# A change to a kernel

A Trainium2 kernel in raw Bass. Each change is traced through the code before it is run; then its result is given, and at the end why.

## The inputs

From the reference program:

~~~python
kernel_name = 'mk_prb_d4_jaxref_r8_d00b11'
~~~

The reference program's inputs, by name, type and shape:

~~~text
L0_attn_x: float32 [1, 1024, 256]
L0_attn_Wqd: float32 [256, 64]
L0_attn_Wqu: float32 [64, 256]
L0_attn_Wqr: float32 [64, 1024]
L0_attn_Wkvd: float32 [256, 64]
L0_attn_Wku: float32 [64, 256]
L0_attn_Wvu: float32 [64, 256]
L0_attn_Wkr: float32 [256, 64]
L0_attn_Wo: float32 [256, 256]
L0_ffn_W_gate: float32 [16, 256]
L0_ffn_W_qkv: float32 [768, 256]
L1_attn_Ws: float32 [256, 32]
L1_attn_Wa: float32 [256, 32]
L1_attn_Wo: float32 [256, 256]
L1_attn_bo: float32 [256]
L1_ffn_SU_ug: float32 [256]
L1_ffn_SU_dp: float32 [1024]
L1_ffn_Wscale_ug: float32 [2048]
L1_ffn_Wscale_dp: float32 [256]
L1_ffn_W_up: float32 [1024, 256]
L1_ffn_W_gate: float32 [1024, 256]
L1_ffn_W_down: float32 [256, 1024]
L2_attn_w_qkv: float32 [768, 256]
L2_attn_w_out: float32 [256, 256]
L2_ffn_gate_w: float32 [8, 256]
L2_ffn_w_gate: float32 [8, 128, 256]
L2_ffn_w_up: float32 [8, 128, 256]
L2_ffn_w_down: float32 [8, 256, 128]
L2_ffn_sh_gate: float32 [256, 256]
L2_ffn_sh_up: float32 [256, 256]
L2_ffn_sh_down: float32 [256, 256]
L2_ffn_se_gate_w: float32 [1, 256]
L3_attn_Wq: float32 [256, 256]
L3_attn_bq: float32 [256]
L3_attn_Wk: float32 [256, 256]
L3_attn_bk: float32 [256]
L3_attn_Wv: float32 [256, 256]
L3_attn_bv: float32 [256]
L3_attn_Wg: float32 [256, 256]
L3_attn_bg: float32 [256]
L3_ffn_w1: float32 [704, 256]
L3_ffn_w2: float32 [704, 256]
L3_ffn_w3: float32 [256, 704]
~~~

## The kernel

This version passes the check below. Parts that the changes do not touch are left out, as marked.

~~~python
from contextlib import ExitStack
import numpy as np
import concourse.bass as bass
from concourse import mybir
F32, F32R, BF16 = mybir.dt.float32, mybir.dt.float32r, mybir.dt.bfloat16
ALU = mybir.AluOpType
ACT = mybir.ActivationFunctionType
AX = mybir.AxisListType.X
P = 128
T, D = 1024, 256
NT, DC = T // P, D // P
HALF = 512
H, HD, RD, LAT = 16, 16, 64, 64
GH = 4
NG = H // GH
HV, VW = HD + 1, 32
RANK = 32
INTER, E, F3 = 1024, 8, 704
FC = INTER // P
# ... lines 20 to 22 left out
Q_PARTS = (0, 0, 0, 1, 1, 2)
K_PARTS = (0, 1, 2, 0, 1, 0)
STACK = len(Q_PARTS) * HD
# ... lines 26 to 48 left out
def is_mla(i):
    return i < 2 * NG and i % 2 == 0
def is_shared(i):
    return i < 2 * NG and i % 2 == 1
# ... lines 53 to 60 stand in the diff
        products += [("rope", ROPE_AT[i, kt], k) for k in range(4)]
    if (i, kt) == (2 * NG - 1, 1):
        products += [("wdn", u) for u in range(FC // 2)]
    return products
def max_window(i, first):
    if i == 1:
        return [(0, kt) for kt in range(KEY_KT, max_end(1))]
# ... lines 68 to 74 left out
        if (i, kt) in window:
# ... lines 76 to 80 left out
    through, n = {}, 0
    for name, count in names:
        n += count
        through[name] = n
    return through
def build(nc, ins, out):
    with ExitStack() as ctx:
# ... lines 88 to 94 left out
        def sem(name):
            return ctx.enter_context(nc.semaphore(name))
# ... lines 97 to 99 left out
        xn = sb("xn", [P, NT, D])
        xnT = sb("xnT", [P, DC, T])
        fT = sb("fT", [P, DC, T])
# ... lines 103 to 105 left out
        Kg = sb("Kg", [P, T], BF16)
# ... lines 107 to 109 left out
        OT = sb("OT", [P, T])
        WA = sb("WA", [P, 7186])
        WB = sb("WB", [P, 4352])
        identf = sb("identf", [P, P])
# ... lines 114 to 121 left out
        ln = sb("ln", [P, 5, NT])
# ... lines 123 to 133 left out
        gam = sb("gam", [P, 12])
# ... lines 135 to 139 left out
        Q1, K1 = over("OT", "Q1", [P, T]), over("Ks", "K1", [P, T])
        up_high, up_low = over("Vh", "up_high", [P, DC, INTER]), over("WB", "up_low", [P, DC, INTER])
        gt_high, gt_low = over("xn", "gt_high", [P, DC, INTER]), over("Ks", "gt_low", [P, DC, INTER], 4 * T)
        xh_high, xh_low = over("xnT", "xh_high", [P, DC, T]), over("fT", "xh_low", [P, DC, T])
# ... lines 144 to 157 left out
        psA = ctx.enter_context(nc.psum_tensor("psA", [P, 2, 2 * HALF], F32))
        psD = ctx.enter_context(nc.psum_tensor("psD", [P, 2, HALF], F32))
        psO = ctx.enter_context(nc.psum_tensor("psO", [P, 2 * HALF], F32))
# ... lines 161 to 174 left out
        w_o0, w_g0, w_qkv0 = part(DC, D), part(DC, H), part(DC, 3 * D)
# ... lines 176 to 185 left out
        w_up, w_dn, ws_dp = part(DC, INTER), part(FC, D), part(D)
        part = carve(Ks[:, 4 * T:])
        w_gt, h256, w_o1, w_sa = part(DC, INTER), part(DC, D), part(DC, D), part(DC, 2 * RANK)
# ... lines 189 to 199 left out
        qk1 = gate[0:2 * RANK, 0, :]
# ... lines 201 to 206 left out
        def split_place(u):
            if u < 2:
                b = (Pr[:, 6 * T:6 * T + 3 * HALF], WA[:, w_qkv0_at:w_qkv0_at + 3 * HALF])[u]
                return (slot(Pr, 2), xnT[:, 1, :])[u], b.bitcast(BF16).rearrange("p (s t) -> p s t", s=3)
            b = 2560 * (u % 3)
            return (Pr[:, b:b + T],
                    Pr[:, b + T:b + 2560].bitcast(BF16).rearrange("p (s t) -> p s t", s=3))
# ... lines 214 to 263 left out
        def maxima(i):
            return i + 1 if i < 2 * NG else (2 * NG + 1 if i == "L1" else i + 2)
        def maxima_of(i):
            return 2 * NG + 1 if i == "L1" else maxima(i)
# ... lines 268 to 274 stand in the diff
            + [("xnT2", DC), ("qk2", 4), ("v2", 2), ("cT", 1)]
            + [(f"att{i}", A_GROUP) for i in GROUPS[2]] + [("oT2", DC), ("gate2", E + DC)]
# ... lines 277 to 284 stand in the diff
                    if nxt is not None and kt == max_end(nxt):
                        names.append((f"mrow{nxt}", 1))
                    g, units = beside(groups, i, kt)
                    for item in beside_products(i, kt):
                        names.append(("".join(map(str, item[:2])), 1))
                    names.append((f"max{g} at {i}.{kt}", len(units)))
                    if kt == 1 and i - 1 in groups:
# ... lines 292 to 298 stand in the diff
        PRE0 = [("lat",), ("kr",), ("nope", 0), ("rope", 0), ("nope", 2), ("rope", 1), ("gq", 0)]
        among = {4: ("qr2",), 23: ("router",), 26: ("v0",), 33: ("nope", 1), 36: ("nope", 3)}
        for k, item in enumerate(first_max):
# ... lines 302 to 304 left out
        DU = numbered(
# ... lines 306 to 312 left out
        def d_place(n):
            banks = [psD[:, 0, :], psD[:, 1, :], psO[:, 0:HALF], psO[:, HALF:2 * HALF]]
            for first, last in WIDE:
                if first < n <= last:
                    k = (n - first - 1) % 4
                    return banks[k], n - 4 if n - 4 > first else (first if k < 2 else 0)
# ... lines 319 to 321 left out
        x_in = [sem(f"x_in{u}") for u in range(NT // 2)]
        consts_in, w0_in, w1_in, w2_in, w3_in, moe_in, w1b_in, w3m_in = (
# ... lines 324 to 330 stand in the diff
        ed_cut, ed_split, hid2_cut, hid2_split = (sem(n) for n in ("ed_cut", "ed_split", "hid2_cut", "hid2_split"))
        x2_cut, x2_split, piece_cut, piece_split = (sem(n) for n in ("x2_cut", "x2_split", "piece_cut", "piece_split"))
        dn_cut, dn_split, hid1_cut, hid1_split = (sem(n) for n in ("dn_cut", "dn_split", "hid1_cut", "hid1_split"))
        parts1_ready, xh_split = sem("parts1_ready"), sem("xh_split")
        up_cut, gt_cut, xh_cut, low1_ready = sem("up_cut"), sem("gt_cut"), sem("xh_cut"), sem("low1_ready")
        ident_in, w0b_in = sem("ident_in"), sem("w0b_in")
        dve_step, pool_step = sem("dve_step"), sem("pool_step")
        v_cleared, rotated, zeros_ready = sem("v_cleared"), sem("rotated"), sem("zeros_ready")
        ln_var, ln_std, xn_ready = sem("ln_var"), sem("ln_std"), sem("xn_ready")
        kr_ready, rope_sum, rope_high, rope_low = sem("kr_ready"), sem("rope_sum"), sem("rope_high"), sem("rope_low")
        nope_low, nope_stored, rope_stored = sem("nope_low"), sem("nope_stored"), sem("rope_stored")
        kr_in, kr2_in, kr_sum = sem("kr_in"), sem("kr2_in"), sem("kr_sum")
        rope_placed, first_rest_in, nope_cut = sem("rope_placed"), sem("first_rest_in"), sem("nope_cut")
        first_in = [sem(f"first_in{n}") for n in range(2)]
        spare_ready, first_sum, qr2_ready = sem("spare_ready"), sem("first_sum"), sem("qr2_ready")
        rt_shift, rt_exp, ksel_ready = sem("rt_shift"), sem("rt_exp"), sem("ksel_ready")
        split_done, late_split_done = sem("split_done"), sem("late_split_done")
        split_stored = [sem(f"split_stored{n}") for n in range(3)]
        mla_in, rest_in = ([sem(f"{s}{n}") for n in range(2)] for s in ("mla_in", "rest_in"))
        shared_in = [sem(f"shared_in{n}") for n in range(2)]
        stack_in = [sem(f"stack_in{n}") for n in range(4)]
        max_ready, mrow_in = sem("max_ready"), sem("mrow_in")
        pv_done, masked = sem("pv_done"), sem("masked")
        butterflies, had_ready, ones1_ready = sem("butterflies"), sem("had_ready"), sem("ones1_ready")
        se_args, se_ready, comb_ready, comb_out = (
            sem(n) for n in ("se_args", "se_ready", "comb_ready", "comb_out"))
        comb_in = [sem(f"comb_in{e}") for e in range(E)]
        high3_ready = sem("high3_ready")
        low3_ready, hid_split = sem("low3_ready"), sem("hid_split")
        w3m_cut, w3m_split = sem("w3m_cut"), sem("w3m_split")
        hid_cut = sem("hid_cut")
        gsum_ready, quantised = sem("gsum_ready"), sem("quantised")
        gated, cum_ready, y3_ready, stored = sem("gated"), sem("cum_ready"), sem("y3_ready"), sem("stored")
# ... lines 364 to 368 left out
        def _(sp):
# ... lines 370 to 400 left out
            halves = [slice(half * HALF, (half + 1) * HALF) for half in range(2)]
# ... lines 402 to 549 left out
        def _(pool):
# ... lines 551 to 574 left out
            pool.tensor_tensor(wq_low[:], WA[:, 2 * DC * P:2 * DC * P + 2 * T], wq_high[:],
                               ALU.subtract).then_inc(q_parts_ready, 1)
            pool.wait_ge(kr_ready, 1)
            pool.tensor_tensor(Kr2[0:RD, :], kr, slot(Kr, 0, RD).bitcast(F32), ALU.subtract).then_inc(kr_ready, 1)
            def rope_add(p):
                pool.wait_ge(d_drained, DU[f"rope{p}"])
                v, b = rope_place(p)
                pool.tensor_tensor(v, v, b, ALU.add).then_inc(rope_sum, 1)
            def rope_rest(p):
                pool.wait_ge(rope_high, p + 1)
                v, b = rope_place(p)
                pool.tensor_tensor(v.bitcast(F32R), v, b, ALU.subtract).then_inc(rope_low, 1)
            def nope_rest(u):
                pool.wait_ge(a_drained, A[f"nope{u}"])
                high_part, v = nope_place(u)
                pool.tensor_tensor(v.bitcast(F32R), v, high_part, ALU.subtract).then_inc(nope_low, 1)
# ... lines 591 to 595 left out
            def split_step(u, k, done=split_done):
# ... lines 597 to 603 left out
                else:
                    pool.tensor_tensor(b[:, 2], v, b[:, 1], ALU.subtract).then_inc(done, 1)
# ... lines 606 to 640 left out
                            pool.wait_ge(w1_in, 16 * N_W1)
                        for step in steps_1[STEPS_AT[kt]:STEPS_AT[kt + 1]]:
                            butterfly(*step)
            pool.wait_ge(w1b_in, 16 * N_W1B)
            link(pool.tensor_scalar(h256[:, 0, :], h256[:, 0, :], su[:, 0:1], None, ALU.mult))
            pool.tensor_scalar(h256[:, 1, :], h256[:, 1, :], su[:, 1:2], None, ALU.mult).then_inc(had_ready, 1)
            for cut, low, w, high_part in ((up_cut, up_low, w_up, up_high), (gt_cut, gt_low, w_gt, gt_high)):
                pool.wait_ge(cut, 1)
                for c in range(DC):
                    pool.tensor_tensor(low[:, c, :], w[:, c, :], high_part[:, c, :], ALU.subtract).then_inc(low1_ready, 1)
            pool.wait_ge(dn_cut, 2)
            pool.tensor_tensor(dn_low[:], w_dn, dn_high[:], ALU.subtract).then_inc(dn_split, 1)
            pool.wait_ge(d_filled, DU["up1"])
            clear_values()
            split(5, A["xnT2"] + 3, done=late_split_done)
            split(6, A["xnT2"] + 4, done=late_split_done)
# ... lines 657 to 666 left out
            for e in range(E):
# ... lines 668 to 670 left out
                pool.wait_ge(a_drained, A["oT2"] + e + 1)
# ... lines 672 to 674 left out
            pool.tensor_tensor(ed_low[:, 0:E // 2], w_ed[:, 0:E // 2], ed_high[0][:], ALU.subtract).then_inc(ed_split, 1)
            pool.wait_ge(w3m_cut, 1)
            pool.tensor_tensor(w3m_low[:], w3m, w3m_high[:], ALU.subtract).then_inc(w3m_split, 1)
            for c in range(DC):
                pool.wait_ge(cum_ready, c + 1)
                pool.wait_ge(d_drained, DU["v3"] + 2 * (c + 1))
                pool.tensor_tensor(slot(Qs, 4 + c), slot(Qs, c), slot(Qs, 6 + c), ALU.mult).then_inc(y3_ready, 1)
        @block.scalar
        def _(act):
            n = [0]
            def take():
                n[0] += 1
                act.wait_ge(a_filled, n[0])
                return psA[:, (n[0] - 1) % 2, :]
            def copy_units(dsts):
# ... lines 690 to 695 stand in the diff
                    act.wait_ge(ln_var, norms[0])
                    s = slice(u * NT // pieces, (u + 1) * NT // pieces)
                    act.activation(ln[:, 1, s], ln[:, 0, s], ACT.Sqrt).then_inc(ln_std, 1)
            norms = [0]
            def value_units():
                for u in range(2):
                    src = take().rearrange("p (j h d) -> p j h d", j=4, h=H)
                    for j in range(4):
                        op = act.activation(Vh_heads(4 * u + j)[:, :, 0:HD], src[:, j], ACT.Copy)
                    op.then_inc(a_drained, 1)
            def attention(groups):
                for i in groups:
                    for kt in range(NT):
                        s = NT * i + kt
# ... lines 710 to 716 stand in the diff
                        q0 = kt * P
                        if kt < NT // 2:
                            for h in range(GH):
                                src = take()
                                act.activation(place[:, h, q0:T], src[:, q0:T], ACT.Exp,
                                               scale=score_scale(i)).then_inc(a_drained, 1)
                        else:
                            for h in range(0, GH, 2):
                                src = take().rearrange("p (h t) -> p h t", h=2)
                                act.activation(place[:, h:h + 2, q0:T], src[:, :, q0 - HALF:HALF], ACT.Exp,
# ... lines 727 to 737 stand in the diff
                    act.dma_start(Qr[MLA_ONE:MLA_ONE + 1, 0:GH * T].bitcast(F32), mrow[:]).then_inc(mrow_in, 16)
                else:
                    o = stack_place(i)
                    act.dma_start(Qs[:].bitcast(BF16)[STACK:STACK + 1, o:o + GH * T], mrowb[:]).then_inc(mrow_in, 16)
            def rope_cut(p):
# ... lines 743 to 751 left out
                act.activation(b.bitcast(F32R), v, ACT.Copy).then_inc(rope_high, 1)
            def nope(u):
# ... lines 754 to 757 left out
                high_part, v = nope_place(u)
                act.activation(v, src, ACT.Copy)
                act.activation(high_part.bitcast(F32R), src, ACT.Copy).then_inc(a_drained, 1)
            def output(i):
                act.wait_ge(pv_done, NT * (i + 1))
                if f"o{i - 1}" in DU:
                    act.wait_ge(d_drained, DU[f"o{i - 1}"])
                if i == GROUPS[2][0]:
                    act.wait_ge(comb_out, 16)
                act.activation(OT[:], psO[:], ACT.Copy).then_inc(o_drained, 1)
# ... lines 768 to 770 left out
            act.activation(wq_high[:], WA[:, 2 * DC * P:2 * DC * P + 2 * T], ACT.Copy).then_inc(wq_high_ready, 1)
            src = take()
            act.activation(lat[:], src, ACT.Copy)
            act.activation(lat_parts[0:LAT, :], src[0:LAT, :], ACT.Copy).then_inc(a_drained, 1)
            src = take()
            act.activation(nope_place(0)[0].bitcast(F32R), src, ACT.Copy).then_inc(nope_cut, 1)
            act.activation(nope_place(0)[1], src, ACT.Copy).then_inc(a_drained, 1)
            act.wait_ge(kr_sum, 1)
            act.activation(slot(Kr, 0, RD), kr, ACT.Copy)
            act.activation(slot(Kr, 1, RD), kr, ACT.Copy).then_inc(kr_ready, 1)
            src = take()
            act.activation(nope_place(2)[0].bitcast(F32R), src, ACT.Copy).then_inc(nope_cut, 1)
            rope_cut(0)
            act.activation(nope_place(2)[1], src, ACT.Copy).then_inc(a_drained, 1)
            rope_cut(1)
            for item in PRE0:
                if item == ("nope", 1) or item == ("nope", 3):
                    nope(item[1])
                elif item[0] == "qr2":
                    act.wait_ge(rope_placed, 2)
                    act.activation(Qr2[0:RD, :], Qr[0:RD, 0:GH * T].bitcast(F32), ACT.Copy).then_inc(qr2_ready, 1)
                elif item[0] == "gq":
                    copy_units([split_place(item[1])[0]])
                elif item[0] == "router":
                    act.activation(rt[:, 0, :], take()[:, 0:NT * H], ACT.Copy).then_inc(a_drained, 1)
# ... lines 796 to 799 left out
            act.activation(rt[:, 2, :], rt[:, 1, :], ACT.Exp).then_inc(rt_exp, 1)
            maxima_row(0)
            act.wait_ge(split_stored[0], 16)
# ... lines 803 to 829 stand in the diff
            for m in range(FC):
                src = take()
                if m >= 2:
                    act.wait_ge(d_drained, DU["pv1"] + 2 * (m - 1))
# ... lines 834 to 837 left out
                else:
                    act.wait_ge(d_filled, DU["pv1"])
                    half = slice(m * FC // 2, (m + 1) * FC // 2)
                    act.activation(dn_high[:, half], w_dn[:, half], ACT.Copy).then_inc(dn_cut, 1)
# ... lines 842 to 865 left out
            act.wait_ge(a_filled, A[f"att{LAST}"])
            for c in range(DC):
                act.activation(x2_high[:, c, :], xnT[:, c, :], ACT.Copy).then_inc(x2_cut, 1)
# ... lines 869 to 871 left out
            for m in range(E + DC):
                src = take()
                if m >= 2:
                    act.wait_ge(d_drained, DU["gsum"] + 2 * (m - 1))
# ... lines 876 to 878 left out
                if m >= DC:
                    act.activation(hid2_high[:, m - DC, :], slot(Qs, m - DC), ACT.Copy).then_inc(hid2_cut, 1)
                if m == E - 1:
                    act.wait_ge(moe_in, 16 * N_MOE)
                    for half in range(2):
                        act.activation(ed_high[half][:], w_ed[:, half * E // 2:(half + 1) * E // 2],
                                       ACT.Copy).then_inc(ed_cut, 1)
            act.wait_ge(w3m_in, 16 * N_W3M)
            act.wait_ge(d_filled, DU["up2"])
            act.activation(w3m_high[:], w3m, ACT.Copy).then_inc(w3m_cut, 1)
            std()
            srcs = []
            for c in range(DC):
                srcs.append(take())
                act.activation(xn_high[:, c, :], srcs[c], ACT.Copy).then_inc(high3_ready, 1)
            for c in range(DC):
                act.activation(xnT[:, c, :], srcs[c], ACT.Copy).then_inc(a_drained, 1)
# ... lines 896 to 902 left out
            def cut(m):
# ... lines 904 to 917 left out
        def _(dve):
            n = [0]
            steps = [0]
            def take():
                n[0] += 1
                dve.wait_ge(d_filled, n[0])
                return d_place(n[0])[0]
# ... lines 925 to 938 left out
            def norm(tiles=(0, NT)):
                js, s = range(*tiles), slice(*tiles)
                for j in js:
                    op = dve.bn_aggr(mv[:, j, :], stat[:, j, :])
                link(op)
                dve.tensor_scalar(ln[:, 0, s], mv[:, s, 1], EPS_LN, None, ALU.add).then_inc(ln_var, 1)
                norms[0] += 1
                dve.wait_ge(ln_std, norms[0])
                link(dve.reciprocal(ln[:, 2, s], ln[:, 1, s]))
                link(dve.tensor_tensor(ln[:, 3, s], ln[:, 0, s], ln[:, 2, s], ALU.mult))
                link(dve.tensor_tensor(ln[:, 3, s], ln[:, 3, s], ln[:, 1, s], ALU.add))
                link(dve.tensor_scalar(ln[:, 3, s], ln[:, 3, s], 0.5, None, ALU.mult))
                link(dve.reciprocal(ln[:, 4, s], ln[:, 3, s]))
                for j in js:
                    dve.tensor_scalar(xn[:, j, :], x[:, j, :], mv[:, j, 0:1], ln[:, 4, j:j + 1],
                                      ALU.subtract, ALU.mult).then_inc(xn_ready, 1)
            norms = [0]
            def rope(p):
# ... lines 957 to 960 left out
                elif p == 5:
                    dve.wait_ge(a_drained, A["gq1"])
                for dst, table in zip(rope_place(p), (cos, sin)):
                    for half in range(2):
                        c = slice(half * HALF, (half + 1) * HALF)
                        dve.tensor_tensor(dst[:, c], take(), table[:, c], ALU.mult).then_inc(d_drained, 1)
# ... lines 967 to 974 left out
            def split(u, filled, rows=P):
# ... lines 976 to 981 left out
                dve.tensor_tensor(b[:, 2], v, b[:, 1], ALU.subtract).then_inc(split_done, 1)
# ... lines 983 to 993 left out
            def maxima_rows(dst, rows):
                if max_n[0] > 1:
                    dve.wait_ge(mrow_in, 16 * (max_n[0] - 1))
                src = take()
# ... lines 998 to 1005 stand in the diff
                    cols = slice(g * GH * HD, (g + 1) * GH * HD)
                    shared = is_shared(i)
                    dst = otmp[:] if shared else xn[:, 4 * b:4 * b + 4, cols].rearrange("p j (h d) -> p j h d", h=GH)
                    dve.tensor_tensor(dst, src[:, :, :, 0:HD], rec[:].unsqueeze(3).broadcast_to([P, 4, GH, HD]),
                                      ALU.mult).then_inc(d_drained, 1)
                    dve.wait_ge(d_drained, n[0])
                    if shared:
                        xs = x[:, 4 * b:4 * b + 4, cols].rearrange("p j (h d) -> p j h d", h=GH)
                        link(dve.tensor_tensor(xs, xs, otmp[:], ALU.add))
                    if i == 2 * NG - 1:
                        stats((4 * b, 4 * b + 4))
# ... lines 1017 to 1025 left out
            def magnitudes():
# ... lines 1027 to 1032 left out
                dve.tensor_reduce(gam[0:last, 3:4], w33[0:last, full, :], AX, ALU.add,
                                  apply_absolute_value=True).then_inc(gsum_ready, 1)
            def attention(groups):
                def maxima_row(i):
                    negated_maxima(GH)
                    maxima_rows(mrow if is_mla(i) else mrowb, GH * NT)
# ... lines 1039 to 1044 stand in the diff
                        if nxt is not None and kt == max_end(nxt):
                            maxima_row(nxt)
                        if (i, kt) == (2 * NG - 1, 1):
# ... lines 1048 to 1055 stand in the diff
                        if (i, kt) in ROPE_AT:
                            rope(ROPE_AT[i, kt])
                        row_maxima(beside(groups, i, kt)[1])
                        if kt == 1 and i - 1 in groups:
# ... lines 1060 to 1068 stand in the diff
                dve.tensor_tensor(xs, xs, src, ALU.add).then_inc(d_drained, 1)
            def gated_up(dst, gate_rows, half, scale=None):
                src = take()
                c = slice(half * HALF, (half + 1) * HALF)
                r = gate_rows.shape[0]
                if scale is None:
# ... lines 1075 to 1089 left out
            def query_latent():
                dve.wait_ge(a_drained, A["lat"])
                dve.tensor_tensor(lat_parts[LAT:P, :], lat[0:LAT, :], lat_parts[0:LAT, :],
                                  ALU.subtract).then_inc(q_parts_ready, 1)
# ... lines 1094 to 1101 left out
            def router():
                logits, shifted = (rt[:, k, :].rearrange("p (j h) -> p j h", h=H) for k in range(2))
                small = rt[:, 3, :].rearrange("p (k j) -> p k j", j=NT)
                dve.wait_ge(a_drained, A["router"])
                link(dve.tensor_reduce(small[:, 0], logits, AX, ALU.max))
                top = small[:, 0].unsqueeze(2).broadcast_to([P, NT, H])
                dve.tensor_tensor(shifted, logits, top, ALU.subtract).then_inc(rt_shift, 1)
# ... lines 1109 to 1112 left out
            def gates():
                e_x, ind = (rt[:, k, :].rearrange("p (j h) -> p j h", h=H) for k in (2, 5))
                small = rt[:, 3, :].rearrange("p (k j) -> p k j", j=NT)
                dve.wait_ge(rt_exp, 1)
                link(dve.tensor_reduce(small[:, 2], e_x, AX, ALU.add))
                link(dve.reciprocal(small[:, 3], small[:, 2]))
                link(dve.tensor_copy(sel[:, :, 0, :], ind))
                link(dve.tensor_tensor(sel[:, :, 1, :], ind, small[:, 3].unsqueeze(2).broadcast_to([P, NT, H]), ALU.mult))
            def selected(j):
                by_dim = lambda v: v.rearrange("p (s d h) -> p s d h", s=2, h=H)
                by_head = lambda v: v.rearrange("p (s h d) -> p s h d", s=2, h=H)
                w = sel[:, j].unsqueeze(3).broadcast_to([P, 2, H, HD])
                dve.tensor_tensor(by_dim(kv_tmp).rearrange("p s d h -> p s h d"), by_head(take()), w,
                                  ALU.mult).then_inc(d_drained, 1)
                dve.wait_ge(d_drained, n[0])
                link(dve.tensor_reduce(kvs[:, j], by_dim(kv_tmp), AX, ALU.add))
# ... lines 1129 to 1143 left out
            for item in PRE0:
# ... lines 1145 to 1149 left out
                    key_rope()
                elif item[0] == "router":
                    router()
# ... lines 1153 to 1162 stand in the diff
                              ALU.subtract).then_inc(parts1_ready, 1)
            for j, part, w in MAX1:
                dve.tensor_reduce(mx[:, j, part, 0:1], take()[:, 0:w], AX, ALU.max).then_inc(d_drained, 1)
            negated_maxima(1)
            maxima_rows(mrow, NT)
            at("mrowL1")
            for c in range(DC):
                dve.wait_ge(xh_cut, c + 1)
                dve.tensor_tensor(xh_low[:, c, :], fT[:, c, :], xh_high[:, c, :], ALU.subtract).then_inc(xh_split, 1)
            dve.wait_ge(w1b_in, 16 * N_W1B)
            for j in range(NT):
                src = take()
                link(dve.reciprocal(rec[:, 0, 0:1], src[:, D:D + 1]))
                dve.scalar_tensor_tensor(x[:, j, :], src[:, 0:D], rec[:, 0, 0:1], x[:, j, :],
                                         ALU.mult, ALU.add).then_inc(d_drained, 1)
# ... lines 1178 to 1180 left out
            def hidden_low(m):
                dve.wait_ge(hid1_cut, m + 1)
                dve.tensor_tensor(hid1_low[:, m, :], slot(Qs, m), hid1_high[:, m, :], ALU.subtract).then_inc(hid1_split, 1)
            for m in range(FC):
                dve.wait_ge(a_drained, A["s1"] + m + 1)
# ... lines 1186 to 1207 left out
            dve.tensor_copy(lr[:, 0, :], take()[:, 0:NT * NR]).then_inc(d_drained, 1)
# ... lines 1209 to 1229 left out
            dve.tensor_copy(gam[:, 4:8], src[:, 0:4]).then_inc(d_drained, 1)
            for c in range(DC):
                dve.wait_ge(x2_cut, c + 1)
                dve.tensor_tensor(x2_low[:, c, :], xnT[:, c, :], x2_high[:, c, :], ALU.subtract).then_inc(x2_split, 1)
# ... lines 1234 to 1263 left out
            dve.tensor_copy(gam[:, 11:12], gam[:, 10:11]).then_inc(quantised, 1)
# ... lines 1265 to 1276 left out
            for c in range(DC):
                dve.wait_ge(a_drained, A["xnT3"] - DC + c + 1)
                dve.tensor_tensor(xn_low[:, c, :], xnT[:, c, :], xn_high[:, c, :], ALU.subtract).then_inc(low3_ready, 1)
            for c in range(DC):
                dve.wait_ge(a_drained, A["xnT3"] + c + 1)
# ... lines 1282 to 1287 left out
            for c in range(DC):
                dve.wait_ge(a_drained, A["k3"] + c + 1)
# ... lines 1290 to 1292 left out
            def hidden3_low(m):
                r = f3_rows(m)
                dve.wait_ge(hid_cut, m + 1)
                dve.tensor_tensor(slot(hid_low, m, r), slot(Ks, m, r), slot(hid_high, HIGH_PLACES[m], r),
                                  ALU.subtract).then_inc(hid_split, 1)
            for m in range(F3C):
                dve.wait_ge(a_drained, A["g3"] + m + 1)
# ... lines 1300 to 1310 left out
        def _(pe):
            na, nd = [0], [0]
            def a_unit():
                na[0] += 1
                if na[0] > 2:
                    pe.wait_ge(a_drained, na[0] - 2)
                return psA[:, (na[0] - 1) % 2, :]
# ... lines 1318 to 1323 left out
            def at(name_a, name_d):
                assert name_a is None or na[0] == A[name_a], (name_a, na[0])
                assert name_d is None or nd[0] == DU[name_d], (name_d, nd[0])
            def product(dst, terms, start=True, stop=True):
# ... lines 1328 to 1336 stand in the diff
                op.then_inc(a_filled, 1)
            def features_half(weights, rhs, half, chunks=None):
                dst = d_unit()
                c = slice(half * HALF, (half + 1) * HALF)
                terms = [(weights(k), rhs(k, c)) for k in (chunks or range(DC))]
                product(dst[0:terms[0][0].shape[1], :], terms).then_inc(d_filled, 1)
            def normed(k, c):
                return xnT[:, k, c]
            def cols(w, a, b):
                return lambda k: w[:, k, a:b]
            def transposed(src, ready=None):
                for c in range(DC):
                    dst = a_unit()
                    for j in range(NT):
# ... lines 1351 to 1356 stand in the diff
                    dst = a_unit()
                    beside_ = d_unit() if logits is not None and u == 0 else None
                    for j in range(4):
                        op = product(dst[:, j * D:(j + 1) * D],
                                     [(lhsT(k, tile_cols(4 * u + j)), rhs(k)) for k in chunks])
                        if beside_ is not None:
# ... lines 1363 to 1366 left out
                    op.then_inc(a_filled, 1)
# ... lines 1368 to 1385 left out
            def maxima_transpose(i, heads):
                pe.wait_ge(max_ready, maxima_of(i))
                dst = d_unit()
                pe.transpose(dst[0:heads * NT, 0:P], mneg[:, 0:heads, :].rearrange("p h j -> p (h j)"),
                             identf[:]).then_inc(d_filled, 1)
# ... lines 1391 to 1400 left out
            def score_units(i, kt):
                rows = MLA_ONE + 1 if is_mla(i) else STACK + 1
                def one(heads):
# ... lines 1404 to 1413 left out
                    op.then_inc(a_filled, 1)
                step = 1 if kt < NT // 2 else 2
                return [list(range(h, h + step)) for h in range(0, GH, step)], one
            def values_product(i, kt, halves):
                s = NT * i + kt
                pe.wait_ge(masked, s + 1)
                if kt == 0 and i > 0:
                    pe.wait_ge(o_drained, i)
                for half in halves:
                    if kt * P >= (half + 1) * HALF:
                        continue
                    lo, hi = max(kt * P, half * HALF), (half + 1) * HALF
                    last_kt = hi // P - 1
                    for h in range(GH):
                        e = Pr[:, ((s % 2) * GH + h) * T + lo:((s % 2) * GH + h) * T + hi]
                        op = pe.matmul(psO[h * VW:(h + 1) * VW, lo:hi], values(i, kt, h), e,
                                       start=kt == 0, stop=kt == last_kt, tile_position=(0, h * VW),
# ... lines 1431 to 1439 stand in the diff
                    op.then_inc(d_filled, 1)
            def arrived(i):
# ... lines 1442 to 1448 left out
                elif is_shared(i):
                    pe.wait_ge(shared_in[(i // 2) % 2], 16 * SHARED_DMAS * (i // 4 + 1))
                    pe.wait_ge(a_drained, A["gk"])
                else:
                    pe.wait_ge(stack_in[i % 4], 16 * STACK_DMAS)
            def attention(groups):
                if groups[0] > 0:
                    arrived(groups[0])
                    for j, part, h0, nh, w in MAX_UNITS:
# ... lines 1458 to 1463 stand in the diff
                    if is_mla(i):
                        if i == 0:
# ... lines 1466 to 1473 left out
                    for kt in range(NT):
                        if i == 2 * NG - 1 and kt == OUT0_KT:
# ... lines 1476 to 1483 stand in the diff
                        point, points = 0, len(heads) + (0 if behind is None else 1 + (len(heads) > 2))
                        def some_maxima(p):
# ... lines 1486 to 1515 left out
                        if kt == 1 and i - 1 in groups:
                            output_transposes(i - 1)
# ... lines 1518 to 1525 stand in the diff
                    op = product(dst[:, k * D:(k + 1) * D], terms(tile_cols(2 * u + k)))
                op.then_inc(d_filled, 1)
            def expert_weights_transpose():
                pe.wait_ge(comb_ready, 1)
                dst = a_unit()
# ... lines 1531 to 1533 left out
                op.then_inc(a_filled, 1)
# ... lines 1535 to 1544 left out
            def selected_unit(j):
                product(d_unit(), [(xnT[:, k, tile_cols(j)], w_qkv0[:, k, D:3 * D]) for k in range(DC)]).then_inc(d_filled, 1)
            def shared_key():
# ... lines 1548 to 1552 left out
                op.then_inc(a_filled, 1)
# ... lines 1554 to 1562 left out
            pe.wait_ge(a_drained, A["xnT0"])
            latents = lambda k, c: lat[:, c]
            for item in PRE0:
# ... lines 1566 to 1572 left out
                elif item[0] == "nope":
                    u = item[1]
                    pe.wait_ge(zeros_ready, 1)
                    pe.wait_ge(a_drained, A["lat"])
# ... lines 1577 to 1583 left out
                elif item[0] in ("logits", "router"):
# ... lines 1585 to 1591 left out
                    else:
                        last.then_inc(a_filled, 1)
# ... lines 1594 to 1604 left out
                    j, part, h0, nh, w = item[2]
                    maxima_unit(0, j, h0, nh, w, part)
            maxima_transpose(0, GH)
# ... lines 1608 to 1617 stand in the diff
            for j, part, w in MAX1:
                dst = d_unit()
                diagonal = part == (j >= NT // 2)
                op = pe.matmul(dst[:, 0:w], high(Q1[0:3 * RANK, tile_cols(j)]),
                               high(K1[0:3 * RANK, part * HALF:part * HALF + w]),
                               start=True, stop=not diagonal)
# ... lines 1624 to 1632 left out
            for kt in range(NT):
# ... lines 1634 to 1638 left out
                op.then_inc(a_filled, 1)
            at("s1", "mrowL1")
            pe.wait_ge(a_drained, A["s1"])
# ... lines 1642 to 1644 left out
            pe.wait_ge(xh_split, DC)
            pe.wait_ge(low1_ready, 2 * DC)
# ... lines 1647 to 1666 left out
            pe.wait_ge(a_drained, A["xnT2"])
# ... lines 1668 to 1674 left out
            pe.matmul(d_unit()[:, 0:4], onesf[:], gam[:, 0:4], start=True, stop=True).then_inc(d_filled, 1)
            pe.wait_ge(d_drained, DU[f"o{LAST}"])
# ... lines 1677 to 1679 left out
            def weights2(m, g):
                low = egu_low[:, g] if m < E else (sg_low, su_low)[g][:]
# ... lines 1682 to 1727 left out
            cut = lambda k, c: (xn_high, xn_low)[k // DC][:, k % DC, c]
# ... lines 1729 to 1803 left out
~~~

## The check

Each version is built for the chip and then run in the instruction-level simulator with its race detector on. The run must end, and the outputs must be finite and agree with the reference within bounds. A version can fail by a data race, a semaphore race, a deadlock, NaN or inf, wrong values, a read of memory that it has not written, or a refusal by the build. The simulator fills memory that was never written with NaN and refuses most reads of bytes that still belong to an earlier tile.

## Change 1, to the kernel above

~~~diff
--- before.py
+++ after.py
@@ -53,8 +53,9 @@
 def head_group(i):
     return i // 2 if i < 2 * NG else i - 2 * NG
 ROPE_AT = {(0, 0): 2, (0, 1): 3, (1, 5): 4, (2, 0): 5, (3, 5): 6, (4, 0): 7}
-KV_AT = {(0, 0): range(0, NT // 2), (0, 1): range(NT // 2, NT)}
-KEY_KT = 2
+KV_FIRST = range(0, NT // 2)
+KV_AT = {(0, 0): range(NT // 2, NT)}
+KEY_KT = 1
 def beside_products(i, kt):
     products = [("kv", j) for j in KV_AT.get((i, kt), ())]
     if (i, kt) in ROPE_AT:
@@ -268,7 +269,7 @@
         A_GROUP = 4 * GH + 4 * GH // 2
         A = numbered(
             [("xnT0", DC), ("lat", 1), ("nope0", 1), ("nope2", 1), ("gq0", 1), ("router", 1), ("v0", 2), ("nope1", 1),
-             ("nope3", 1), ("half of the first", GH * KEY_KT), ("gk", 1), ("gq1", 1), ("att0", A_GROUP - GH * KEY_KT)]
+             ("nope3", 1), ("half of the first", GH * KEY_KT), ("gq1", 1), ("gk", 1), ("att0", A_GROUP - GH * KEY_KT)]
             + [(f"att{i}", A_GROUP) for i in GROUPS[0][1:-1]]
             + [("half of the last", GH * OUT0_KT), ("oT0", DC), (f"att{2 * NG - 1}", A_GROUP - GH * OUT0_KT)]
             + [("xnT1", DC), ("qk1", 1), ("v1", 2), ("xh", DC), ("s1", NT), ("gate1", FC)]
@@ -277,8 +278,11 @@
             + [("xnT3", DC), ("k3", DC), ("g3", DC), ("sig3", F3C)])
         NMAX = len(MAX_UNITS)
         DOWN0_AT = range(NT // 2, NT)
+        HALF0_KT = 6
         def d_attention(groups):
             names = [(f"max{groups[0]}", NMAX), (f"mrow{groups[0]}", 1)]
+            if groups[0] == 0:
+                names += [(f"kv{j}", 1) for j in KV_FIRST]
             for i in groups:
                 nxt = i + 1 if i + 1 in groups else None
                 for kt in range(NT):
@@ -292,7 +296,9 @@
                         names.append((f"o{i - 1}", 2))
                     if i == 2 * NG - 1 and kt in DOWN0_AT:
                         names.append((f"down0 at {kt}", 1))
-            return names + [(f"o{groups[-1]}", 2)]
+                    if (i, kt) == (2 * NG - 1, HALF0_KT):
+                        names.append((f"half of o{i}", 1))
+            return names + [(f"o{groups[-1]}", 1 if groups[0] == 0 else 2)]
         MAX1 = [(j, part, min(HALF, (j + 1) * P) if part == 0 else (j + 1) * P - HALF)
                 for j in range(NT) for part in range(1 + (j >= NT // 2))]
         first_max = [("max", 0, u) for u in FIRST_MAX]
@@ -324,7 +330,7 @@
             sem(n) for n in ("consts_in", "w0_in", "w1_in", "w2_in", "w3_in", "moe_in", "w1b_in", "w3m_in"))
         a_filled, a_drained, d_filled, d_drained = (
             sem(n) for n in ("a_filled", "a_drained", "d_filled", "d_drained"))
-        o_drained = sem("o_drained")
+        o_drained, half0_out, k1_ready = sem("o_drained"), sem("half0_out"), sem("k1_ready")
         wq_high_ready, q_parts_ready = sem("wq_high_ready"), sem("q_parts_ready")
         wsu_in = sem("wsu_in")
         ed_split2 = sem("ed_split2")
@@ -690,6 +696,10 @@
                 for dst in dsts:
                     src = take()
                     act.activation(dst, src[0:dst.shape[0], :] if len(dst.shape) == 2 else src, ACT.Copy).then_inc(a_drained, 1)
+            def copy_halves(dst):
+                for half in range(2):
+                    src = take().rearrange("p (c t) -> p c t", c=DC)
+                    act.activation(dst[:, :, half * HALF:(half + 1) * HALF], src, ACT.Copy).then_inc(a_drained, 1)
             def std(pieces=NT // 2):
                 for u in range(pieces):
                     norms[0] += 1
@@ -710,7 +720,7 @@
                         if i == 2 * NG - 1 and kt == OUT0_KT:
                             copy_units([fT[:, c, :] for c in range(DC)])
                         if (i, kt) == (0, KEY_KT):
-                            copy_units([Kg[0:STACK + 1, :], split_place(1)[0]])
+                            copy_units([split_place(1)[0], Kg[0:STACK + 1, :]])
                         if s >= 2:
                             act.wait_ge(pv_done, s - 1)
                         place = Pr[:, (s % 2) * GH * T:(s % 2 + 1) * GH * T].rearrange("p (h t) -> p h t", h=GH)
@@ -727,11 +737,20 @@
                                                scale=score_scale(i)).then_inc(a_drained, 1)
                         if kt == 0 and i > groups[0]:
                             output(i - 1)
+                        if (i, kt) == (2 * NG - 1, HALF0_KT - 1):
+                            act.wait_ge(pv_done, NT * i + NT // 2)
+                            act.wait_ge(d_drained, DU[f"o{i - 1}"])
+                            act.activation(OT[:, 0:HALF], psO[:, 0:HALF], ACT.Copy).then_inc(half0_out, 1)
                         if (i, kt - 1) in ROPE_AT:
                             rope_cut(ROPE_AT[i, kt - 1])
                         if i + 1 in groups and kt == max_end(i + 1):
                             maxima_row(i + 1)
-                output(groups[-1])
+                if groups[0] == 0:
+                    std(1)
+                    act.wait_ge(pv_done, NT * 2 * NG)
+                    act.activation(OT[:, HALF:T], psO[:, HALF:T], ACT.Copy).then_inc(o_drained, 1)
+                else:
+                    output(groups[-1])
             def maxima_row(i):
                 act.wait_ge(d_drained, DU[f"mrow{i}"])
                 if is_mla(i):
@@ -803,27 +822,30 @@
             attention(GROUPS[0])
             act.activation(up_high[:], w_up, ACT.Copy).then_inc(up_cut, 1)
             std(1)
-            copy_units([xnT[:, c, :] for c in range(DC)])
+            copy_halves(xnT)
             src = take()
-            q, k = src[0:RANK, :], src[RANK:2 * RANK, :]
+            q = src[0:RANK, :]
             act.activation(qk1, src[0:2 * RANK, :], ACT.Copy)
             act.activation(Q1[0:RANK, :], q, ACT.Copy)
-            act.activation(K1[RANK:2 * RANK, :], k, ACT.Copy)
-            act.activation(K1[0:RANK, :], k, ACT.Copy)
+            act.wait_ge(k1_ready, 1)
             act.activation(Q1[2 * RANK:3 * RANK, :], q, ACT.Copy).then_inc(a_drained, 1)
             for u in range(2):
                 src = take().rearrange("p (j d) -> p j d", d=D)
                 act.activation(V1[:, 4 * u:4 * u + 4, 0:D], src, ACT.Copy).then_inc(a_drained, 1)
             act.wait_ge(w1b_in, 16 * N_W1B)
             act.activation(gt_high[:], w_gt, ACT.Copy).then_inc(gt_cut, 1)
-            copy_units([fT[:, c, :] for c in range(DC)])
-            act.wait_ge(a_drained, A["xh"])
-            for c in range(DC):
+            act.activation(gam[:, 0:1], ln[:, 1, 0:1], ACT.Exp)
+            def cut_transformed(c):
+                act.wait_ge(a_drained, A["xh"] - DC + c + 1)
                 act.activation(xh_high[:, c, :], fT[:, c, :], ACT.Copy).then_inc(xh_cut, 1)
+            copy_units([fT[:, 0, :]])
+            cut_transformed(0)
+            copy_units([fT[:, 1, :]])
             for kt in range(NT):
                 src = take()
                 act.activation(slot(Pr, kt)[:, kt * P:T], src[:, kt * P:T], ACT.Exp,
                                scale=float(1.0 / np.sqrt(RANK))).then_inc(a_drained, 1)
+            cut_transformed(1)
             def cut_hidden(m):
                 act.wait_ge(d_drained, DU["pv1"] + 2 * (m + 1))
                 act.activation(hid1_high[:, m, :], slot(Qs, m), ACT.Copy).then_inc(hid1_cut, 1)
@@ -998,8 +1020,8 @@
                 dst = dst[0:rows, :]
                 dve.tensor_copy(dst.bitcast(F32R) if dst.dtype == F32 else dst,
                                 src[0:rows, 0:P]).then_inc(d_drained, 1)
-            def outputs(i):
-                for b in range(2):
+            def outputs(i, halves=(0, 1)):
+                for b in halves:
                     src = take().rearrange("p (j h v) -> p j h v", j=4, h=GH)
                     link(dve.reciprocal(rec[:], src[:, :, :, HD]))
                     g = head_group(i)
@@ -1039,6 +1061,10 @@
                 if groups[0] > 0:
                     row_maxima(MAX_UNITS)
                 maxima_row(groups[0])
+                if groups[0] == 0:
+                    gates()
+                    for j in KV_FIRST:
+                        selected(j)
                 for i in groups:
                     nxt = i + 1 if i + 1 in groups else None
                     for kt in range(NT):
@@ -1048,8 +1074,6 @@
                             for u in range(FC // 2):
                                 down_weights(u)
                         for j in KV_AT.get((i, kt), ()):
-                            if j == 0:
-                                gates()
                             selected(j)
                             if j == NT - 1:
                                 shared_key_value()
@@ -1060,9 +1084,15 @@
                             outputs(i - 1)
                         if i == 2 * NG - 1 and kt in DOWN0_AT:
                             add_down(kt - DOWN0_AT[0])
+                        if (i, kt) == (2 * NG - 1, HALF0_KT):
+                            outputs(i, (0,))
                 if groups[0] > 0:
                     magnitudes()
-                outputs(groups[-1])
+                    outputs(groups[-1])
+                else:
+                    norm((0, NT // 2))
+                    outputs(groups[-1], (1,))
+                    norm((NT // 2, NT))
             def add_down(u):
                 src = take().rearrange("p (j d) -> p j d", j=2)
                 xs = x[:, 2 * u:2 * u + 2, :]
@@ -1153,10 +1183,14 @@
                 elif item[0] == "max":
                     row_maxima([item[2]])
             attention(GROUPS[0])
-            norm()
             at(f"o{2 * NG - 1}")
             link(dve.memset(K1[3 * RANK:3 * RANK + 1, :].bitcast(F32), 1.0))
             dve.memset(V1[:, :, D:D + 1], 1.0).then_inc(ones1_ready, 1)
+            dve.wait_ge(a_filled, A["qk1"])
+            k = psA[RANK:2 * RANK, (A["qk1"] - 1) % 2, :]
+            dve.tensor_copy(K1[RANK:2 * RANK, :], k)
+            dve.tensor_copy(K1[0:RANK, :], k).then_inc(k1_ready, 1)
+            dve.wait_ge(k1_ready, 1)
             dve.wait_ge(a_drained, A["qk1"])
             dve.tensor_tensor(Q1[RANK:2 * RANK, :], qk1[0:RANK, :], Q1[0:RANK, :], ALU.subtract).then_inc(parts1_ready, 1)
             dve.tensor_tensor(K1[2 * RANK:3 * RANK, :], qk1[RANK:2 * RANK, :], K1[RANK:2 * RANK, :],
@@ -1328,9 +1362,11 @@
                 for k, (lhsT, rhs) in enumerate(terms):
                     op = pe.matmul(dst, lhsT, rhs, start=start and k == 0, stop=stop and k == len(terms) - 1)
                 return op
-            def features(weights, rhs, chunks=None):
+            def features(weights, rhs, chunks=None, ready=None):
                 dst = a_unit()
                 for half in range(2):
+                    if ready is not None:
+                        pe.wait_ge(a_drained, A[ready] - 1 + half)
                     c = slice(half * HALF, (half + 1) * HALF)
                     terms = [(weights(k), rhs(k, c)) for k in (chunks or range(DC))]
                     op = product(dst[0:terms[0][0].shape[1], c], terms)
@@ -1351,6 +1387,15 @@
                         if ready is not None and c == 0:
                             pe.wait_ge(xn_ready, ready + j + 1)
                         op = pe.transpose(dst[:, tile_cols(j)], src[:, j, c * P:(c + 1) * P], identf[:])
+                    op.then_inc(a_filled, 1)
+            def transposed_halves(src, ready):
+                for half in range(2):
+                    dst = a_unit()
+                    for j in range(half * NT // 2, (half + 1) * NT // 2):
+                        pe.wait_ge(xn_ready, ready + j + 1)
+                        for c in range(DC):
+                            at_ = c * HALF + (j % (NT // 2)) * P
+                            op = pe.transpose(dst[:, at_:at_ + P], src[:, j, c * P:(c + 1) * P], identf[:])
                     op.then_inc(a_filled, 1)
             def value_units(lhsT, rhs, chunks, logits=None):
                 for u in range(2):
@@ -1431,9 +1476,12 @@
                                        skip_group_check=True)
                 if 1 in halves:
                     op.then_inc(pv_done, 1)
-            def output_transposes(i):
-                pe.wait_ge(o_drained, i + 1)
-                for b in range(2):
+            def output_transposes(i, halves=(0, 1)):
+                if halves == (0,):
+                    pe.wait_ge(half0_out, 1)
+                else:
+                    pe.wait_ge(o_drained, i + 1)
+                for b in halves:
                     dst = d_unit()
                     for j in range(4):
                         op = pe.transpose(dst[:, tile_cols(j)], OT[:, tile_cols(4 * b + j)], identf[:])
@@ -1458,6 +1506,9 @@
                         maxima_unit(groups[0], j, h0, nh, w, part)
                     maxima_transpose(groups[0], GH)
                     expert_weights_transpose()
+                if groups[0] == 0:
+                    for j in KV_FIRST:
+                        selected_unit(j)
                 behind = None
                 for i in groups:
                     nxt = i + 1 if i + 1 in groups else None
@@ -1476,8 +1527,8 @@
                             pe.wait_ge(d_drained, DU[f"o{2 * NG - 2}"])
                             transposed(xn)
                         if (i, kt) == (0, KEY_KT):
+                            features(cols(w_qkv0, P, 2 * P), normed)
                             shared_key()
-                            features(cols(w_qkv0, P, 2 * P), normed)
                         heads, one = score_units(i, kt)
                         g, ahead = beside(groups, i, kt)
                         ahead = beside_products(i, kt) + ahead
@@ -1518,8 +1569,10 @@
                         if i == 2 * NG - 1 and kt in DOWN0_AT:
                             pe.wait_ge(a_drained, A["oT0"])
                             down(kt - DOWN0_AT[0], lambda t: [(fT[:, k, t], w_o0[:, k, :]) for k in range(DC)])
+                        if (i, kt) == (2 * NG - 1, HALF0_KT):
+                            output_transposes(i, (0,))
                 values_product(*behind, (0, 1))
-                output_transposes(groups[-1])
+                output_transposes(groups[-1], (1,) if groups[0] == 0 else (0, 1))
             def down(u, terms):
                 dst = d_unit()
                 for k in range(2):
@@ -1608,10 +1661,9 @@
             at("nope3", "mrow0")
             attention(GROUPS[0])
             at(f"att{2 * NG - 1}", f"o{2 * NG - 1}")
-            transposed(xn, ready=NT)
-            pe.wait_ge(a_drained, A["xnT1"])
+            transposed_halves(xn, NT)
             pe.wait_ge(w1b_in, 16 * N_W1B)
-            features(cols(w_sa, 0, 2 * RANK), normed)
+            features(cols(w_sa, 0, 2 * RANK), normed, ready="xnT1")
             value_units(normed, lambda k: w_o1[:, k, :], range(DC))
             pe.wait_ge(a_drained, A["qk1"])
             pe.wait_ge(parts1_ready, 2)
~~~

### Trace

1. Hunks, in order.
 - `KV_FIRST`, `KV_AT`, `KEY_KT = 1`: value units 0..3 move ahead of the first score step, units 4..7 sit at (0,0), the key step moves to kt 1.
 - `A`: `gq1` is numbered before `gk`.
 - `d_attention`: adds `kv0..3`, `half of o3`, and a final `o3` of 1.
 - Semaphores `half0_out` and `k1_ready` are new.
 - ACT: `copy_halves`, the swapped Kg/xnT[:,1] copies, the half OT copy at kt 5, `std(1)` and then the OT upper half.
 - ACT after attention: K1 copies removed, a wait on `k1_ready`, a dummy Exp into `gam[:,0:1]`, the `xh_high` copies interleaved.
 - DVE: `outputs(i, halves)`, early `gates`/`selected`, split `norm`, K1 copies straight from psA.
 - PE: `features(ready=)`, `transposed_halves`, partial `output_transposes`, early `selected_unit`, swapped key step.

2. D numbering at the start. PE issues `maxima_transpose(0, GH)`, then `selected_unit(0..3)`, then kt 0 with kv 4..7 and rope 2. DVE takes the mrow0 unit, runs `gates()`, `selected(0..3)`, `selected(4..7)`, rope 2. The names are mrow0, kv0..kv3, kv4..kv7, rope2: they agree. `gates` waits `rt_exp >= 1`, which ACT raises before its own `maxima_row(0)`, so there is no cycle.

3. Key step. With `KEY_KT=1`, kt 0 makes GH*1 = 4 A units, which matches `GH * KEY_KT`. PE then fills gq1 and gk; ACT copies `[split_place(1)[0], Kg...]` in that order. Does the copy into `xnT[:,1,:]` hit a later reader? All eight value units are issued in kt 0, before gq1 on PE, and rope 3 and later use `lat_parts`. The body of `shared_key` is left out; no reader of xnT is visible there. The maxima window for group 1 now starts at kt 1; its waits are partly left out.

4. Half output. At kt 5 ACT waits `pv_done >= NT*3 + 4 = 28`, which is the product of kt 3, the last to write psO[:,0:512] (`last_kt` = 3). PE then writes only the bank of half 1. The ACT read of bank 0 is therefore ordered and on another bank. OT is free because ACT waits `d_drained >= DU["o2"]`. PE waits `half0_out` at kt 6; ACT raises it at kt 5 without needing any kt 6 unit. No cycle. The last output waits `pv_done >= 32` and raises `o_drained` to 4, as `pe.wait_ge(o_drained, i + 1)` asks for i = 3.

5. Residual tiles. `down` units 0 and 1 (tiles 0..3) are added at kt 4 and 5. `outputs(3,(0,))` at kt 6 follows `add_down(2)`, so the statistics of tiles 0..3 see finished x. At kt 7 `add_down(3)` touches tiles 6 and 7, before `outputs(3,(1,))`. D names at kt 6 are down, then half of o3, equal to the order on both PE and DVE.

6. Split norm. `norm((0,4))` raises `ln_var`; ACT `std(1)` has slice 0:8, so it also takes roots of old ln[:,0,4:8]. These bytes were written by the first norm. The second `std(1)` rewrites ln[:,1,0:8] after `norm((4,8))` has raised `ln_var`; the first norm's DVE reads precede that. Values 4:8 are then right. One increment and one wait were added on each side, so the counts agree. xn_ready still rises in order j = 0..7.

7. Transposes by halves. Half 0 waits xn_ready 9..12 and writes columns c*512 + j*128; half 1 waits 13..16. Each unit is 1024 columns, and ACT views it as (c t) and writes xnT[:, :, half]. Two units match `("xnT1", DC)`. `features(ready="xnT1")` waits for the end minus 1, then the end: each half of xnT is complete before it is read.

8. K1 copies. DVE waits `a_filled >= A["qk1"]`, then reads `psA[RANK:2 * RANK, (A["qk1"] - 1) % 2, :]`. ACT takes the same unit on the same count and runs `act.activation(qk1, src[0:2 * RANK, :], ACT.Copy)`, partitions 0..63 of the same two banks. Is there a wait between them? ACT waits `k1_ready` only before its third copy, after the qk1 and Q1 reads. DVE waits `a_drained` only after its own reads. So the ACT read of partitions 32..63 and the DVE read of partitions 32..63 are both released by one increment and nothing orders them. The Trainium skill's "PSUM — Partial Sum Buffer" states that two engines on one bank and quadrant collide even when both only read, ScalarE with VectorE included. This is a bank conflict on the chip; whether the detector marks two reads is not shown. PE cannot overwrite early, since ACT's a_drained follows k1_ready. The tensor_copy operands are legal: PSUM input, SBUF output, 32-aligned starts.

9. Dummy Exp. It reads ln[:,1,0:1], written by ACT's own Sqrt and ordered through DVE and PE before the xnT units. The gam column 0 write comes long before `magnitudes()`. Lines that fill column 0 are left out; no fault is visible.

10. The xh cuts. `xh_high` is `over("xnT", ..., [P, DC, T])`, so `xh_high[:, 0, :]` is the memory of xnT[:,0,:]. Before, both copies stood behind `act.wait_ge(a_drained, A["xh"])`, so both xh units were filled before xnT was overwritten. Now ACT copies the first unit to fT[:,0,:], waits `a_drained >= A["xh"] - 1` and writes `xh_high[:, 0, :]`, all before it takes the second unit. Does the second xh unit still read xnT[:,0,:]? Its PE lines are left out, but `w_gt, h256, ...` carves h256 as `part(DC, D)`, with both row chunks scaled by `su`. It is a 256-row transform of the 256 features, so each output chunk sums over k = 0 and k = 1. The rhs available is `normed`, which reads xnT[:, k, c] for both k.

11. Is there any order between them? With units numbered X+1 and X+2, ACT needs a_filled X+1, then its own a_drained X+1. PE's `a_unit` for X+2 needs only a_drained X. No wait makes ACT's xnT[:,0,:] write follow a_filled X+2. PE may be streaming xnT[:,0,:] for the second output chunk while ACT overwrites it. In-order issue on PE does not help, because ACT never waits for X+2 there. `cut_transformed(1)` after the scores is safe: both units are filled by then.

12. Remaining. fT[:,c,:] readers (`xh_low` on DVE, over fT) wait `xh_cut >= c + 1`. For c = 0 DVE writes fT[:,0,:] after ACT has read it; for c = 1 the second xh_cut comes after the copy. PE waits `xh_split >= DC`. No cycle: the scores need maxima from DVE, and DVE reaches xh_low after `at("mrowL1")`.

13. Weighing. Counts, halves and norm trace clean. Two unordered pairs remain: ACT and DVE on one psA bank and quadrant (step 8), met first and certain from the printed lines; and the ACT write of xnT[:,0,:] against PE's second xh unit (steps 10 and 11), resting on the left-out product lines but strongly implied by the shapes. Both are the same class. The forecast is a data race.

Verdict before the run: it fails with a data race (chance of passing: 24 in 100).

### Result

The version failed with a data race.

~~~text
PsumBankConflict: PSUM bank conflict (core 0): Activation READ(psA) and the earlier DVE READ(psA) both use PSUM bank 2, partitions 32-63, and nothing orders them: the earlier instruction is DVE instruction #522 and engine Activation is only synchronized with DVE instructions through #518.
Prior Instruction I-2888 : DVE TensorCopy out=[dt.float32r@K1_57_set:[[1024, 32], [1, 1024]]] in=[dt.float32@psA_set+66560:[[2048, 32], [1, 1024]]]  update:S[k1_ready]++1
Current Instruction I-1371 : ACT Activation wait:S[a_filled]>=210 out=[dt.float32@gate_set:[[2048, 64], [1, 1024]]] in=[dt.float32@psA_set+1024:[[2048, 64], [1, 1024]], 0, 1, 0] func=ActivationFunctionType.Copy 
~~~

## Trying a fix

Step 8 found it: ACT's `qk1` copy (I-1371) and DVE's second K1 copy (#522) read psA bank 2, partitions 32-63, unordered. The `k1_ready` wait must precede the `qk1` copy; Q1 reads only partitions 0-31. Step 11's likely xnT race gets a wait for `A["xh"]` fills.

~~~diff
--- before.py
+++ after.py
@@ -826,7 +826,7 @@
             src = take()
             q = src[0:RANK, :]
-            act.activation(qk1, src[0:2 * RANK, :], ACT.Copy)
             act.activation(Q1[0:RANK, :], q, ACT.Copy)
             act.wait_ge(k1_ready, 1)
+            act.activation(qk1, src[0:2 * RANK, :], ACT.Copy)
             act.activation(Q1[2 * RANK:3 * RANK, :], q, ACT.Copy).then_inc(a_drained, 1)
             for u in range(2):
@@ -840,4 +840,5 @@
                 act.activation(xh_high[:, c, :], fT[:, c, :], ACT.Copy).then_inc(xh_cut, 1)
             copy_units([fT[:, 0, :]])
+            act.wait_ge(a_filled, A["xh"])
             cut_transformed(0)
             copy_units([fT[:, 1, :]])
~~~

ACT now reads partitions 32-63 only after both DVE copies, and `a_drained` still follows every read of the unit. DVE raises `k1_ready` after waiting only for the fill, so no cycle arises. The added `a_filled` wait needs no drain beyond the first xh unit, which ACT has already given. No count changes. The remaining risk is a left-out reader of xnT, fT or `gam` that the first conflict hid. Chance of passing: 82 in 100.

The patched version passed the check.

The run confirms that the patched order satisfies the check; the patched version was not run on a chip. The moved `k1_ready` wait cures the bank conflict and gives up the overlap of DVE's K1 reads with ACT's `qk1` copy. The `a_filled` wait guesses at left-out xh lines, no run tested it alone, and it gives up cutting the first chunk before the second xh unit is filled.

## Why change 1 failed

The rule that decides the case is in the Trainium skill's "PSUM — Partial Sum Buffer": two engines that access one bank and quadrant at the same time conflict even when both only read. Before the change ACT made the K1 copies itself, and DVE read only SBUF after `a_drained`. By that page, overlapping reads on a chip raise `PSUM_COLLISION` and mostly return wrong data, so a chip would be harmed whenever the two reads coincide (not run).

The trace in hindsight. The forecast was right, by the real cause: step 8 decided it. The result settles its doubt whether the checker marks two reads; it does.

Step 3 is false in "All eight value units are issued in kt 0": units 0..3 are issued before kt 0, units 4..7 in it. Its conclusion holds, as all eight still precede gq1.

Step 4 counts the last group as 3. `NG = H // GH` is 4, so `2 * NG - 1` is 7: ACT's two waits are `pv_done >= 60` and `pv_done >= 64`, the drained unit is `o6`, and `o_drained` ends at 8. The same slip stands where steps 1, 4 and 5 write `o3`, `o2` or `outputs(3, ...)`. The ordering argument does not depend on the number and still holds.

Steps 10 and 11 rest on the left-out product lines for the xh units. The message does not name that pair, so a second race on `xnT[:, 0, :]` is only likely. The patched version puts a wait there, and its pass does not show that the wait was needed. Step 3's remark on `lat_parts` and step 9's on `gam` also lean on left-out lines.

To carry over. When part of a PSUM evacuation moves to a second engine, compare bank and 32-partition quadrant of every read released by the same fill, reads against reads included, and require different banks, disjoint quadrants or an order between the reads.
